# Row gathers of the expert phase on the Pool queue: unrolled and fed straight from the index tables, with some waits of the attention loop moved or removed

A Trainium2 kernel in raw Bass, reviewed for correctness before it was run.

## The reference

~~~python
import numpy as np
import jax
import jax.numpy as jnp
def _softmax(x, axis=-1):
    return jax.nn.softmax(x, axis=axis)
def _gelu(x):
    return jax.nn.gelu(x, approximate=True)
def _silu(x):
    return jax.nn.silu(x)
def _sigmoid(x):
    return jax.nn.sigmoid(x)
def _layernorm(x, axis=-1, eps=1e-05):
    m = jnp.mean(x, axis=axis, keepdims=True)
    v = jnp.var(x, axis=axis, keepdims=True)
    return (x - m) / jnp.sqrt(v + eps)
def _scatter_add(tgt, idx, src, axis=0):
    return tgt.at[idx].add(src)
def _segment_sum(src, seg, n):
    return jax.ops.segment_sum(src, seg, n)
kernel_name = 'mk_xattn_ffn_d1_seqx_r4_51124d'
def setup_inputs(seed: int=0):
    np.random.seed(seed)
    _w = jnp.asarray
    def _rec_inputs():
        import jax
        import jax.numpy as jnp
        _rk = jax.random.key(seed)
        x = 7.22e-05 + 1 * jax.random.normal(jax.random.fold_in(_rk, 1), (2, 1024, 256), jnp.float32)
        _lenS = 1024 - jax.random.randint(jax.random.fold_in(_rk, 7), (2,), 0, max(1, 1024 // 4) + 1, jnp.int32)
        _lenS2 = 77 - jax.random.randint(jax.random.fold_in(_rk, 8), (2,), 0, max(1, 77 // 4) + 1, jnp.int32)
        _ctx_1024P = jax.random.normal(jax.random.fold_in(_rk, 11), (2, 16, 256), jnp.float32)
        _ctx_1024c = jax.random.dirichlet(jax.random.fold_in(_rk, 511), 0.3 * jnp.ones((16,), jnp.float32), (2, 77))
        _ctx_1024t = jnp.einsum('bsk,bkd->bsd', _ctx_1024c, _ctx_1024P)
        _ctx_1024t = _ctx_1024t * jax.lax.rsqrt(jnp.mean(jnp.square(_ctx_1024t)) + 1e-12) * 0.953939
        ctx_1024 = 4.13588e-05 + 0.999923 * (_ctx_1024t + 0.3 * jax.random.normal(jax.random.fold_in(_rk, 611), (2, 77, 256), jnp.float32))
        return (x, ctx_1024)
    x, ctx_1024 = _rec_inputs()
    def _L0_xattn_setup():
        import jax, jax.numpy as jnp
        import numpy as np
        N_HEAD = 16
        key = jax.random.key(seed)
        ks = jax.random.split(key, 5)
        b, l, d = (4, 512, 256)
        dh = d // N_HEAD
        return {'q': jax.random.normal(ks[0], (b, l, d), dtype=jnp.float32), 'kv': jax.random.normal(ks[1], (b, l, d), dtype=jnp.float32), 'Wq': jax.random.normal(ks[2], (d, d), dtype=jnp.float32) * 0.02, 'Wkv': jax.random.normal(ks[3], (2 * dh, d), dtype=jnp.float32) * 0.02, 'Wc': jax.random.normal(ks[4], (d, d), dtype=jnp.float32) * 0.02}
    _L0_xattn_all = _L0_xattn_setup()
    _L0_xattn_in = {k: v for k, v in _L0_xattn_all.items() if k in ('Wq', 'Wkv', 'Wc')}
    del _L0_xattn_all
    def _L0_ffn_setup():
        import jax, jax.numpy as jnp
        import numpy as np
        HIDDEN = 256
        INTER = 512
        NUM_EXPERTS = 8
        TOPK = 2
        STD = 0.02
        key = jax.random.key(seed)
        k1, k2, k3, k4 = jax.random.split(key, 4)
        return {'hidden_states': jax.random.normal(k1, (1, 512, HIDDEN), dtype=jnp.float32), 'w1': jax.random.normal(k2, (NUM_EXPERTS, 2 * INTER, HIDDEN), dtype=jnp.float32) * STD, 'w2': jax.random.normal(k3, (NUM_EXPERTS, HIDDEN, INTER), dtype=jnp.float32) * STD, 'router_w': jax.random.normal(k4, (NUM_EXPERTS, HIDDEN), dtype=jnp.float32) * STD}
    _L0_ffn_all = _L0_ffn_setup()
    _L0_ffn_in = {k: v for k, v in _L0_ffn_all.items() if k in ('w1', 'w2', 'router_w')}
    del _L0_ffn_all
    return {'x': x, 'ctx_1024': ctx_1024, 'L0_xattn_Wq': _L0_xattn_in['Wq'], 'L0_xattn_Wkv': _L0_xattn_in['Wkv'], 'L0_xattn_Wc': _L0_xattn_in['Wc'], 'L0_ffn_w1': _L0_ffn_in['w1'], 'L0_ffn_w2': _L0_ffn_in['w2'], 'L0_ffn_router_w': _L0_ffn_in['router_w']}
def reference(x, ctx_1024, L0_xattn_Wq, L0_xattn_Wkv, L0_xattn_Wc, L0_ffn_w1, L0_ffn_w2, L0_ffn_router_w):
    import jax
    import jax.numpy as jnp
    def _L0_xattn_ref(q, kv, Wq, Wkv, Wc):
        import jax, jax.numpy as jnp
        import numpy as np
        N_HEAD = 16
        b, l, d = q.shape
        h = N_HEAD
        dh = d // h
        qp = jnp.einsum('bld,ed->ble', q, Wq)
        scores = jnp.einsum('bld,bmd->blm', qp, kv)
        idx = jnp.argmax(scores, axis=-1)
        mem = jnp.take_along_axis(kv, idx[..., None], axis=1)
        mkv = jnp.einsum('bld,ed->ble', mem, Wkv)
        mk, mv = jnp.split(mkv, 2, axis=-1)
        qh = qp.reshape(b, l, h, dh).transpose(0, 2, 1, 3)
        scale = 1.0 / np.sqrt(dh).astype(np.float32)
        logits = jnp.einsum('bhld,bmd->bhlm', qh, mk) * scale
        attn = jax.nn.softmax(logits, axis=-1)
        out = jnp.einsum('bhlm,bmd->bhld', attn, mv)
        out = out.transpose(0, 2, 1, 3).reshape(b, l, d)
        return jnp.einsum('bld,ed->ble', out, Wc)
    def _L0_ffn_ref(hidden_states, w1, w2, router_w):
        import jax, jax.numpy as jnp
        import numpy as np
        HIDDEN = 256
        INTER = 512
        NUM_EXPERTS = 8
        TOPK = 2
        STD = 0.02
        orig_shape = hidden_states.shape
        dtype = hidden_states.dtype
        x = hidden_states.reshape(-1, orig_shape[-1])
        E = w1.shape[0]
        gating = x @ router_w.T
        probs = jax.nn.softmax(gating.astype(jnp.float32), axis=-1)
        topk_w, sel = jax.lax.top_k(probs, TOPK)
        topk_w = topk_w.astype(dtype)
        combine = (jax.nn.one_hot(sel, E, dtype=dtype) * topk_w[..., None]).sum(axis=1)
        h = jnp.einsum('td,eid->tei', x, w1)
        gate = jax.nn.silu(h[..., :INTER])
        y = h[..., INTER:] * gate
        out = jnp.einsum('tei,ehi,te->th', y, w2, combine)
        return out.reshape(orig_shape)
    x = x + _L0_xattn_ref(_layernorm(x, axis=-1), ctx_1024, L0_xattn_Wq, L0_xattn_Wkv, L0_xattn_Wc)
    x = x + _L0_ffn_ref(_layernorm(x, axis=-1), L0_ffn_w1, L0_ffn_w2, L0_ffn_router_w)
    return x
_drawn_inputs = setup_inputs
def setup_inputs(seed=0):
    import zlib
    import numpy as np
    out = dict(_drawn_inputs(seed))
    spreads = {}
    factors = {'L0_xattn_Wq': 8.0, 'L0_ffn_w1': 8.0, 'L0_ffn_w2': 8.0, 'L0_ffn_router_w': 8.0}
    for name, (base, spread) in spreads.items():
        noise = np.random.default_rng([zlib.crc32(name.encode()), seed]).standard_normal(out[name].shape)
        drawn = base * np.exp(spread * noise) if base else spread * noise
        out[name] = jnp.asarray(drawn.astype(out[name].dtype))
    for name, factor in factors.items():
        out[name] = (out[name] * factor).astype(out[name].dtype)
    return out
~~~

## The kernel before

This version passed the check below.

Parts that the change does not touch are left out, as marked.

~~~python
from contextlib import ExitStack
import concourse.bass as bass
from concourse import mybir
F32 = mybir.dt.float32
F32R = mybir.dt.float32r
F16 = mybir.dt.float16
BF16 = mybir.dt.bfloat16
I32 = mybir.dt.int32
U32 = mybir.dt.uint32
ALU = mybir.AluOpType
ACT = mybir.ActivationFunctionType
AX = mybir.AxisListType
ds = bass.ds
P = 128
D = 256
DC = D // P
B = 2
S = 1024
TB = S // P
T = B * TB
HT = TB // 2
NK = 77
H = 16
DH = D // H
NP = H // 2
HS = P // 2
UH = DH + 1
WG = D + NK
E = 8
FI = 512
FC = FI // P
BLK = 2 * S * B // P + E - 1
GR = 3
SCALE = 0.25
MASK = -1e30
EPS = 1e-5
assert BLK % GR == 0 and DH ** -0.5 == SCALE
HI_A, LO_A, ONE, HI_B = 0, DH, 2 * DH, 3 * DH
def build(nc, x, ctxT, Wq, WqT, WkvT, WcT, routerT, w1T, w2T, out):
    xn2_rows = nc.dram_tensor("xn2_rows", [T * P, D], F32).ap()
    y_rows = nc.dram_tensor("y_rows", [BLK * P, D], F32).ap()
    with ExitStack() as ctx:
        def sb(name, shape, dt=F32):
            return ctx.enter_context(nc.sbuf_tensor(name, shape, dt))
        def sem(name):
            return ctx.enter_context(nc.semaphore(name))
        ps = ctx.enter_context(nc.psum_tensor("ps", [P, 8, 512], F32))
# ... lines 48 to 64 left out
        X = sb("X", [P, T, D])
        CT = sb("CT", [P, DC, B * NK])
        WQ = sb("WQ", [P, DC, D])
        WGT = sb("WGT", [P, B, DC, WG])
        WKV = sb("WKV", [P, DC, 2 * DH])
        WC = sb("WC", [P, DC, D])
        RT = sb("RT", [P, DC, E])
# ... lines 72 to 100 left out
        f1 = sb("f1", [P, T])
        f2 = sb("f2", [P, T])
        eq = sb("eq", [P, T, E])
        o1 = sb("o1", [P, T, E])
        o2 = sb("o2", [P, T, E])
        lm = sb("lm", [P, T, E])
        ex = sb("ex", [P, T, E])
        sme = sb("sme", [P, T])
        wt = sb("wt", [P, 2, T])
        cnt = sb("cnt", [P, T, E], BF16)
        ce = sb("ce", [P, E, T])
        nb = sb("nb", [P, E])
        cum = sb("cum", [P, E, E])
        end = sb("end", [P, E])
        base = sb("base", [P, E])
        slf = sb("slf", [P, T, E])
        pick = sb("pick", [P, T, E])
        slot = sb("slot", [P, 2, T])
        sloti = sb("sloti", [P, 2 * T], I32)
        bki = sb("bki", [P, 2 * T], I32)
        rmi = sb("rmi", [P, 2 * T], I32)
        bkh = sb("bkh", [P, 2 * T], F16)
        rmf = sb("rmf", [P, 2 * T])
        asel = sb("asel", [P, 4, P], F16)
        ebf = sb("ebf", [P, BLK])
        eb = sb("eb", [P, BLK], I32)
        idx = sb("idx", [P, BLK], U32)
        W1 = sb("W1", [P, E, DC, 2 * FI])
        W2 = sb("W2", [P, E, FC, D])
        ixs = [sb(f"ixs{j}", [P, 1], U32) for j in range(GR)]
        six = [sb(f"six{j}", [P, 1], U32) for j in range(4)]
        pT1 = pT[:].rearrange("p n q -> p (n q)")
        sc = pT1[:, 0:TB * NK].rearrange("p (t n) -> p t n", n=NK)
        nh = 2 * T * BLK // 2
        bsel = pT1[:, 0:nh].bitcast(F16).rearrange("p (t b) -> p t b", b=BLK)
        bval = pT1[:, nh:2 * nh].bitcast(F16).rearrange("p (t b) -> p t b", b=BLK)
        ebc = pT1[:, 2 * nh:2 * nh + BLK * E].rearrange("p (b e) -> p b e", e=E)
        yT = pT1[:, 0:FI].rearrange("p (c q) -> p c q", c=FC)
        xn = on
        xT = oT
        qs1 = qs[:].rearrange("p s h w -> p (s h w)")
        xg = xn2
        xgT = qs1[:, 0:D].rearrange("p (c q) -> p c q", c=DC)
        sg = qs1[:, D:D + FI]
        yb = qs1[:, D + FI:D + 2 * FI]
        ob = oT[:].rearrange("p t c q -> p t (c q)")
        ya = on
        acc = WQ
        x_in = [sem(f"x_in{i}") for i in range(B)]
        wts_in = sem("wts_in")
        expw_in = sem("expw_in")
        iotas = sem("iotas")
        consts = sem("consts")
        ln_st = sem("ln_st")
        ln_mv = sem("ln_mv")
        ln_v = sem("ln_v")
        ln_r = sem("ln_r")
        g_mm = sem("g_mm")
        g_out = sem("g_out")
        kv_mm = sem("kv_mm")
# ... lines 161 to 182 left out
        mT_ok = sem("mT_ok")
        l2_mm = sem("l2_mm")
        ex_ok = sem("ex_ok")
        pv_mm = sem("pv_mm")
        rd_ok = sem("rd_ok")
        on_ok = sem("on_ok")
        o_tr = sem("o_tr")
        oT_ok = sem("oT_ok")
        wc_mm = sem("wc_mm")
        x2_ok = sem("x2_ok")
        st2_ok = sem("st2_ok")
        mv2_ok = sem("mv2_ok")
        v2_ok = sem("v2_ok")
        rs2_ok = sem("rs2_ok")
        xn2_ok = sem("xn2_ok")
        xn2_out = sem("xn2_out")
        x2_tr = sem("x2_tr")
        x2T_ok = sem("x2T_ok")
        r_mm = sem("r_mm")
        rl_ok = sem("rl_ok")
        rt = sem("rt")
        lm_ok = sem("lm_ok")
        exr_ok = sem("exr_ok")
        cnt_b = sem("cnt_b")
        pre_mm = sem("pre_mm")
        asel_ok = sem("asel_ok")
        asel_used = sem("asel_used")
        idx_ok = sem("idx_ok")
        eb_ok = sem("eb_ok")
        six_ok = sem("six_ok")
        ix_ok = sem("ix_ok")
        g_in = [sem(f"g_in{j}") for j in range(GR)]
        gx_tr = sem("gx_tr")
        gxT_ok = sem("gxT_ok")
        h_mm = sem("h_mm")
        sg_ok = sem("sg_ok")
        y_ok = sem("y_ok")
        y_tr = sem("y_tr")
        yT_ok = sem("yT_ok")
        o_mm = sem("o_mm")
        ob_ok = sem("ob_ok")
        ob_out = [sem(f"ob_out{j}") for j in range(GR)]
        y_in = [sem(f"y_in{j}") for j in range(4)]
        acc_a = sem("acc_a")
        acc_ok = sem("acc_ok")
        out_st = [sem(f"out_st{j}") for j in range(2)]
        block = ctx.enter_context(nc.Block())
        @block.sync
        def _(sp):
            sp.dma_start(X[:, 0:TB, :], x[0:S, :].rearrange("(t p) d -> p t d", p=P)).then_inc(x_in[0], 16)
            sp.dma_start(CT[:], ctxT.rearrange("(c p) n -> p c n", p=P)).then_inc(wts_in, 16)
            sp.dma_start(WQ[:], Wq.rearrange("(c p) n -> p c n", p=P)).then_inc(wts_in, 16)
            sp.dma_start(WKV[:], WkvT.rearrange("(c p) n -> p c n", p=P)).then_inc(wts_in, 16)
            for b in range(B):
                sp.dma_start(WGT[:, b, :, 0:D], WqT.rearrange("(c p) n -> p c n", p=P)).then_inc(wts_in, 16)
            sp.dma_start(WC[:], WcT.rearrange("(c p) n -> p c n", p=P)).then_inc(wts_in, 16)
            sp.dma_start(RT[:], routerT.rearrange("(c p) n -> p c n", p=P)).then_inc(wts_in, 16)
            sp.dma_start(X[:, TB:T, :], x[S:2 * S, :].rearrange("(t p) d -> p t d", p=P)).then_inc(x_in[1], 16)
            for e in range(E):
                sp.dma_start(W1[:, e], w1T[e].rearrange("(c p) n -> p c n", p=P)).then_inc(expw_in, 16)
                sp.dma_start(W2[:, e], w2T[e].rearrange("(c p) n -> p c n", p=P)).then_inc(expw_in, 16)
            with sp.Fori(0, B) as b:
                for s in range(2):
                    sp.wait_ge(xn2_ok, b * 8 + (4 * s + 4))
                    sp.dma_start(xn2_rows[ds(b * S + s * HT * P, HT * P), :].rearrange("(t p) d -> p t d", p=P),
                                 xn2[:]).then_inc(xn2_out, 16)
            with sp.Fori(0, BLK // GR) as i:
                for j in range(GR):
                    sp.wait_ge(ob_ok, i * GR + (j + 1))
                    sp.dma_start(y_rows[ds(i * (GR * P) + j * P, P), :], ob[:, j, :]).then_inc(ob_out[j], 16)
            with sp.Fori(0, T // 2) as i:
                for j in range(2):
                    sp.wait_ge(acc_ok, i * 2 + (j + 1))
                    sp.dma_start(out[ds(i * (2 * P) + j * P, P), :], acc[:, j, :]).then_inc(out_st[j], 16)
            for j in range(2):
                sp.wait_ge(out_st[j], 16 * (T // 2))
        @block.gpsimd
        def _(pool):
            def iota(t, pattern, mult=0, start=0):
                pool.iota(t, pattern=pattern, base=start, channel_multiplier=mult,
                          allow_small_or_imprecise_dtypes=True).then_inc(iotas, 1)
            iota(iota_f[:], [[1, P]])
            iota(iota_p[:], [[0, 1]], 1)
            iota(iota_h[:], [[1, P]])
            iota(blk_h[:], [[1, BLK]])
            iota(blk_f[:], [[1, BLK]])
            iota(tok_h[:], [[P, T]], 1)
            iota(k128[:], [[P, T]])
            iota(desc[:], [[-1, NK]], 0, NK)
            iota(desc_e[:], [[-1, E]], 0, E)
            iota(cum[:], [[1, E], [-1, E]])
            pool.memset(half[:], -0.5).then_inc(iotas, 1)
            pool.wait_ge(iotas, 11)
            pool.wait_ge(ln_v, 1)
            pool.tensor_tensor(rs[:], rs[:], half[:], ALU.pow).then_inc(ln_r, 1)
            with pool.Fori(0, B) as b:
                for s in range(2):
                    pool.wait_ge(v2_ok, b * 2 + (s + 1))
                    pool.tensor_tensor(rs2[:], rs2[:], half[:, 0:HT], ALU.pow).then_inc(rs2_ok, 1)
            pool.wait_ge(idx_ok, 1)
            pool.wait_ge(xn2_out, 16 * 2 * B)
            def gather(i, first):
                for j in range(GR):
                    b = i * GR + j
                    if not first:
                        pool.wait_ge(g_in[j], i * 16)
                        pool.wait_ge(gx_tr, b - (GR - 1))
                    pool.tensor_copy(ixs[j][:], idx[:, ds(b, 1)])
                    pool.drain()
                    pool.indirect_dma_start(out=xg[:, j, :], out_offset=None, in_=xn2_rows,
                                            in_offset=bass.IndirectOffsetOnAxis(ap=ixs[j][:, 0:1], axis=0)
                                            ).then_inc(g_in[j], 16)
            gather(0, True)
            with pool.Fori(1, BLK // GR) as i:
                gather(i, False)
            for j in range(GR):
                pool.wait_ge(ob_out[j], 16 * (BLK // GR))
            def collect(i, first):
                for j in range(2):
                    t = i * 2 + j
                    for k in range(2):
                        n = 2 * j + k
                        if not first:
                            pool.wait_ge(y_in[n], i * 16)
                            pool.wait_ge(acc_ok, t - 1)
                        pool.tensor_copy(six[n][:], sloti[:, ds(t + k * T, 1)].bitcast(U32))
                        pool.drain()
                        pool.indirect_dma_start(out=ya[:, n, :], out_offset=None, in_=y_rows,
                                                in_offset=bass.IndirectOffsetOnAxis(ap=six[n][:, 0:1], axis=0)
                                                ).then_inc(y_in[n], 16)
            collect(0, True)
            with pool.Fori(1, T // 2) as i:
                collect(i, False)
        @block.scalar
        def _(act):
            act.wait_ge(wts_in, 16 * 7)
            act.wait_ge(g_mm, 1)
            for b in range(B):
                act.copy(WGT[:, b, :, D:WG],
                         ps[:, 0, 0:2 * B * NK].rearrange("p (c b n) -> p c b n", c=DC, b=B)[:, :, b, :]
                         ).then_inc(g_out, 1)
            act.wait_ge(ks_tr, 1)
            act.copy(bd0[:], ps[:, 2, 0:4 * P].rearrange("p (b n) -> p b n", b=2 * B)[:, :, 0:NK]
                     .rearrange("p (b o) n -> p b o n", b=B)).then_inc(bd0_ok, 1)
            with act.Fori(0, B) as b:
                for t in range(TB + 1):
                    if t < TB:
                        act.wait_ge(x_tr, b * TB + (t + 1))
                        act.copy(xT[:, t % 2], ps[:, 0, 0:D].rearrange("p (c q) -> p c q", c=DC)).then_inc(xT_ok, 1)
                    if t >= 1:
                        u = t - 1
                        act.wait_ge(q_mm, b * TB + (u + 1))
                        act.copy(qs[:, u % 2].rearrange("p h (c w) -> p h c w", w=DH)[:, :, 0:4:3, :].bitcast(F32R),
                                 ps[:, 1 + u % 2, 0:D].rearrange("p (h w) -> p h w", w=DH).unsqueeze(2)
                                 .broadcast_to([P, H, 2, DH])).then_inc(q_hi, 1)
                    if t >= 2:
                        u = t - 2
                        act.wait_ge(q_tr, b * 2 * TB + (2 * u + 1))
                        act.copy(qT[:, 0:4, u * P:(u + 1) * P],
                                 ps[:, 3 + 2 * (u % 2), :].rearrange("p (n q) -> p n q", q=P)).then_inc(qTa_ok, 1)
                act.wait_ge(q_tr, b * 2 * TB + (2 * TB - 1))
                act.copy(qT[:, 0:4, (TB - 1) * P:TB * P],
# ... lines 345 to 364 left out
            act.activation(ex[:], lm[:], ACT.Exp).then_inc(exr_ok, 1)
            def step(i, first):
                for j in range(GR):
                    b = i * GR + j
                    act.wait_ge(gx_tr, b + 1)
                    act.copy(xgT[:].rearrange("p c q -> p (c q)"), ps[:, 2, 0:D]).then_inc(gxT_ok, 1)
                    if not (first and j == 0):
                        store(b - 1, (j - 1) % GR, i if j else i - 1, first)
                    act.wait_ge(h_mm, b + 1)
                    act.activation(sg[:], ps[:, 0, :], ACT.Silu).then_inc(sg_ok, 1)
            def store(b, j, i, first):
                act.wait_ge(o_mm, b + 1)
                if not first:
                    act.wait_ge(ob_out[j], i * 16)
                act.copy(ob[:, j, :], ps[:, 4, 0:D]).then_inc(ob_ok, 1)
            step(0, True)
            with act.Fori(1, BLK // GR) as i:
                step(i, False)
            store(BLK - 1, GR - 1, BLK // GR - 1, False)
        @block.vector
        def _(dve):
            dve.wait_ge(iotas, 11)
            dve.tensor_scalar(ident[:], iota_f[:], iota_p[:, 0:1], None, ALU.is_equal).then_inc(consts, 1)
            dve.tensor_scalar(tri[:], iota_f[:], iota_p[:, 0:1], None, ALU.is_gt).then_inc(consts, 1)
            dve.memset(ones[:], 1.0).then_inc(consts, 1)
            dve.tensor_scalar(sel_e[:], iota_p[:], float(ONE), None, ALU.is_equal).then_inc(consts, 1)
            dve.tensor_scalar(sel_o[:], iota_p[:], float(HS + ONE), None, ALU.is_equal).then_inc(consts, 1)
            dve.tensor_scalar(neg[:], iota_f[:, 0:H], iota_p[:, 0:1], -1.0, ALU.is_equal, ALU.mult).then_inc(consts, 1)
            dve.tensor_scalar(lt8[:], cum[:], 0.0, None, ALU.is_ge).then_inc(consts, 1)
            dve.memset(ks[:], 0.0).then_inc(consts, 1)
            dve.memset(qs[:], 0.0).then_inc(consts, 1)
# ... lines 396 to 406 left out
            dve.wait_ge(ln_mv, T)
            dve.tensor_scalar(rs[:], mv[:, :, 1], EPS, None, ALU.add).then_inc(ln_v, 1)
            dve.wait_ge(kv_mm, 1)
            kv = ps[0:NK, 1, 0:B * 2 * DH].rearrange("p (b n) -> p b n", b=B)
            for b in range(B):
                for o in range(2):
                    for at in (HI_A, LO_A):
                        dve.tensor_scalar(ks[:, b, o, o * HS + at:o * HS + at + DH].bitcast(F32R),
                                          kv[:, b, 0:DH], SCALE, None, ALU.mult).then_inc(ks_hi, 1)
            dve.tensor_copy(mvb[:], kv[:, :, DH:2 * DH]).then_inc(ks_ok, 1)
            dve.wait_ge(ks_hi, 4 * B)
# ... lines 418 to 425 left out
            with dve.Fori(0, B) as b:
                for t in range(TB + 2):
                    if t < TB:
                        if t >= 2:
                            dve.wait_ge(x_tr, b * TB + (t - 1))
                        dve.tensor_scalar(xn[:, t % 2, :], X[:, ds(b * TB + t, 1), :].rearrange("p a d -> p (a d)"),
                                          mv[:, ds(b * TB + t, 1), 0], rs[:, ds(b * TB + t, 1)],
                                          ALU.subtract, ALU.mult).then_inc(xn_ok, 1)
                    if 1 <= t <= TB:
# ... lines 435 to 464 left out
                for o, sel in enumerate((sel_e, sel_o)):
                    dve.scalar_tensor_tensor(bd[:, o * NK:(o + 1) * NK], bias[:], sel[:, 0:1],
                                             bd0[:, ds(b, 1), o * NK:(o + 1) * NK].rearrange("p a n -> p (a n)"),
                                             ALU.mult, ALU.add).then_inc(bd_ok, 1)
                dve.tensor_scalar(vc[:, 0:DH], mvb[:, ds(b, 1), :].rearrange("p a n -> p (a n)"), cc[:, 0:1], None,
                                  ALU.mult).then_inc(bd_ok, 1)
                dve.tensor_copy(vc[:, DH:UH], cc[:]).then_inc(bd_ok, 1)
# ... lines 472 to 477 left out
                                      AX.X, ALU.max).then_inc(mx_ok, 1)
                for s in range(2):
                    dve.wait_ge(pv_mm, b * 2 * H + (s + 1) * H)
                    for i in range(HT):
                        dve.reciprocal(rden[:, i, :], ps[:, 3 + i, 0:H * UH].rearrange("p (h w) -> p h w", w=UH)[:, :, DH]
                                       ).then_inc(rd_ok, 1)
                    for i in range(HT):
                        dve.wait_ge(rd_ok, b * 8 + (4 * s + i + 1))
                        dve.tensor_tensor(on[:, i, :].rearrange("p (h w) -> p h w", w=DH),
                                          ps[:, 3 + i, 0:H * UH].rearrange("p (h w) -> p h w", w=UH)[:, :, 0:DH],
                                          rden[:, i, :].unsqueeze(2).broadcast_to([P, H, DH]), ALU.mult
                                          ).then_inc(on_ok, 1)
                    for g in range(2):
                        dve.wait_ge(wc_mm, b * 4 + (2 * s + g + 1))
                        xv = X[:, ds(b * TB + (4 * s + 2 * g), 2), :]
                        dve.tensor_tensor(xv, xv, ps[:, (2, 7)[g], :].rearrange("p (t d) -> p t d", d=D), ALU.add
                                          ).then_inc(x2_ok, 1)
                    dve.wait_ge(ln_r, 1)
                    dve.wait_ge(x2_ok, b * 4 + (2 * s + 2))
                    for i in range(HT):
                        dve.bn_stats(st2[:, i, :], X[:, ds(b * TB + (4 * s + i), 1), :].rearrange("p a d -> p (a d)")
                                     ).then_inc(st2_ok, 1)
                    for i in range(HT):
                        dve.wait_ge(ln_r, 1)
                        dve.wait_ge(st2_ok, b * 8 + (4 * s + i + 1))
                        dve.bn_aggr(mv2[:, i, :], st2[:, i, :]).then_inc(mv2_ok, 1)
                    dve.wait_ge(mv2_ok, b * 8 + (4 * s + 4))
                    dve.tensor_scalar(rs2[:], mv2[:, :, 1], EPS, None, ALU.add).then_inc(v2_ok, 1)
                    dve.wait_ge(rs2_ok, b * 2 + (s + 1))
                    dve.wait_ge(xn2_out, b * 32 + 16 * s)
                    for i in range(HT):
                        dve.tensor_scalar(xn2[:, i, :], X[:, ds(b * TB + (4 * s + i), 1), :].rearrange("p a d -> p (a d)"),
                                          mv2[:, i, 0:1], rs2[:, i:i + 1], ALU.subtract, ALU.mult).then_inc(xn2_ok, 1)
                    dve.wait_ge(r_mm, b * 2 + (s + 1))
                    dve.tensor_copy(rl[:, ds(b * TB + 4 * s, HT), :], ps[:, 2, 0:HT * E].rearrange("p (t e) -> p t e", e=E)
                                    ).then_inc(rl_ok, 1)
            links = [0]
            def link(ins):
                links[0] += 1
                ins.then_inc(rt, 1)
                dve.wait_ge(rt, links[0])
            def wide(a):
                return a.unsqueeze(2).broadcast_to([P, T, E])
            dve.wait_ge(rl_ok, 2 * B)
            dese = desc_e[:].unsqueeze(1).broadcast_to([P, T, E])
            link(dve.tensor_reduce(r1[:], rl[:], AX.X, ALU.max))
            dve.tensor_tensor(lm[:], rl[:], wide(r1[:]), ALU.subtract).then_inc(lm_ok, 1)
            link(dve.tensor_tensor(eq[:], rl[:], wide(r1[:]), ALU.is_equal))
            link(dve.tensor_tensor(eq[:], eq[:], dese, ALU.mult))
            link(dve.tensor_reduce(f1[:], eq[:], AX.X, ALU.max))
            link(dve.tensor_tensor(o1[:], eq[:], wide(f1[:]), ALU.is_equal))
            link(dve.scalar_tensor_tensor(rl[:], o1[:], -1e38, rl[:], ALU.mult, ALU.add))
            link(dve.tensor_reduce(r2[:], rl[:], AX.X, ALU.max))
            link(dve.tensor_tensor(eq[:], rl[:], wide(r2[:]), ALU.is_equal))
            link(dve.tensor_tensor(eq[:], eq[:], dese, ALU.mult))
            link(dve.tensor_reduce(f2[:], eq[:], AX.X, ALU.max))
            link(dve.tensor_tensor(o2[:], eq[:], wide(f2[:]), ALU.is_equal))
            dve.tensor_tensor(cnt[:], o1[:], o2[:], ALU.add).then_inc(cnt_b, 1)
            dve.wait_ge(exr_ok, 1)
            link(dve.tensor_reduce(sme[:], ex[:], AX.X, ALU.add))
            link(dve.reciprocal(wt[:, 0, :], sme[:]))
            link(dve.tensor_tensor(ex[:], ex[:], o2[:], ALU.mult))
            link(dve.tensor_reduce(sme[:], ex[:], AX.X, ALU.add))
            link(dve.tensor_tensor(wt[:, 1, :], sme[:], wt[:, 0, :], ALU.mult))
            dve.wait_ge(pre_mm, 1)
            link(dve.tensor_tensor(ce[:], ps[:, 1, 0:E].unsqueeze(2).broadcast_to([P, E, T]),
# ... lines 544 to 547 left out
            link(dve.tensor_tensor(base[:], end[:], nb[:], ALU.subtract))
            link(dve.tensor_scalar(base[:], base[:], float(P), None, ALU.mult))
            link(dve.tensor_tensor(slf[:], ps[:, 0, 0:T * E].rearrange("p (t e) -> p t e", e=E),
                                   base[:].unsqueeze(1).broadcast_to([P, T, E]), ALU.add))
            for k, o in enumerate((o1, o2)):
                link(dve.tensor_tensor(pick[:], slf[:], o[:], ALU.mult))
                link(dve.tensor_reduce(slot[:, k, :], pick[:], AX.X, ALU.add))
            link(dve.tensor_copy(sloti[:], slot[:].rearrange("p k t -> p (k t)")))
            link(dve.tensor_scalar(bki[:], sloti[:], 7, None, ALU.logical_shift_right))
            link(dve.tensor_scalar(rmi[:], sloti[:], P - 1, None, ALU.bitwise_and))
            link(dve.tensor_copy(bkh[:], bki[:]))
            link(dve.tensor_copy(rmf[:], rmi[:]))
            link(dve.tensor_tensor(bsel[:], blk_h[:].unsqueeze(1).broadcast_to([P, 2 * T, BLK]),
                                   bkh[:].unsqueeze(2).broadcast_to([P, 2 * T, BLK]), ALU.is_equal))
            for k in range(2):
                link(dve.tensor_tensor(bval[:, k * T:(k + 1) * T, :], bsel[:, k * T:(k + 1) * T, :],
                                       tok_h[:].unsqueeze(2).broadcast_to([P, T, BLK]), ALU.mult))
            def spread(i, first):
                for j in range(4):
                    if not first:
                        dve.wait_ge(asel_used, i * 4 + (j - 3))
                    dve.tensor_scalar(asel[:, j, :], iota_h[:], rmf[:, ds(i * 4 + j, 1)], None, ALU.is_equal
                                      ).then_inc(asel_ok, 1)
            spread(0, True)
            with dve.Fori(1, 2 * T // 4) as i:
                spread(i, False)
            link(dve.tensor_tensor(ebc[:], blk_f[:].unsqueeze(2).broadcast_to([P, BLK, E]),
                                   end[:].unsqueeze(1).broadcast_to([P, BLK, E]), ALU.is_ge))
            link(dve.tensor_reduce(ebf[:], ebc[:], AX.X, ALU.add))
            dve.tensor_scalar(eb[:], ebf[:], float(E - 1), None, ALU.min).then_inc(eb_ok, 1)
            dve.wait_ge(asel_used, 2 * T)
            dve.tensor_copy(idx[:], ps[:, 2, 0:BLK]).then_inc(idx_ok, 1)
            def step(i):
                for j in range(GR):
                    b = i * GR + j
                    dve.wait_ge(sg_ok, b + 1)
                    dve.tensor_tensor(yb[:], sg[:], ps[:, 1, :], ALU.mult).then_inc(y_ok, 1)
                    dve.wait_ge(y_tr, b + 1)
                    dve.tensor_copy(yT[:].rearrange("p c q -> p (c q)"), ps[:, 3, :]).then_inc(yT_ok, 1)
            with dve.Fori(0, BLK // GR) as i:
                step(i)
            def combine(i, first):
                for j in range(2):
                    t = i * 2 + j
                    if not first:
                        dve.wait_ge(out_st[j], i * 16)
                    dve.wait_ge(y_in[2 * j], i * 16 + 16)
                    dve.scalar_tensor_tensor(acc[:, j, :], ya[:, 2 * j, :], wt[:, 0, ds(t, 1)],
                                             X[:, ds(t, 1), :].rearrange("p a d -> p (a d)"), ALU.mult, ALU.add
                                             ).then_inc(acc_a, 1)
                    dve.wait_ge(y_in[2 * j + 1], i * 16 + 16)
                    dve.wait_ge(acc_a, t + 1)
                    dve.scalar_tensor_tensor(acc[:, j, :], ya[:, 2 * j + 1, :], wt[:, 1, ds(t, 1)], acc[:, j, :],
                                             ALU.mult, ALU.add).then_inc(acc_ok, 1)
            combine(0, True)
            with dve.Fori(1, T // 2) as i:
                combine(i, False)
        @block.tensor
        def _(pe):
# ... lines 607 to 621 left out
            mm.then_inc(ks_tr, 1)
            pe.wait_ge(g_out, B)
            pe.wait_ge(bd0_ok, 1)
            with pe.Fori(0, B) as b:
                def turn_x(t):
                    pe.wait_ge(xn_ok, b * TB + (t + 1))
                    for c in range(DC):
                        mm = pe.transpose(ps[:, 0, c * P:(c + 1) * P], xn[:, t % 2, c * P:(c + 1) * P], ident[:])
                    mm.then_inc(x_tr, 1)
                def project(t):
                    pe.wait_ge(xT_ok, b * TB + (t + 1))
                    if t >= 2:
                        pe.wait_ge(sc_ok, b * TB + (t - 1))
                    for c in range(DC):
                        mm = pe.matmul(ps[:, 1 + t % 2, 0:WG], xT[:, t % 2, c, :],
                                       WGT[:, ds(b, 1), c, :].rearrange("p a n -> p (a n)"),
                                       start=(c == 0), stop=(c == DC - 1))
                    mm.then_inc(q_mm, 1)
                def turn_q(t):
                    pe.wait_ge(q_lo, b * TB + (t + 1))
                    if t >= 2:
                        pe.wait_ge(qTa_ok, b * TB + (t - 1))
                        pe.wait_ge(qTb_ok, b * TB + (t - 1))
                    for g in range(2):
                        for n in range(4):
                            a = 2 * (4 * g + n)
                            mm = pe.transpose(ps[:, 3 + 2 * (t % 2) + g, n * P:(n + 1) * P],
                                              qs[:, t % 2, a:a + 2, :].rearrange("p h w -> p (h w)"), ident[:])
                        mm.then_inc(q_tr, 1)
                pe.wait_ge(rl_ok, b * 2)
                turn_x(0)
                for t in range(TB):
                    project(t)
                    if t + 1 < TB:
                        turn_x(t + 1)
                    turn_q(t)
                pe.wait_ge(oh_ok, b + 1)
                for t in range(TB):
                    pe.matmul(ps[:, 0, 0:NK], ones[:], oh[:, t, :], start=(t == 0), stop=(t == TB - 1))
                for t in range(TB):
                    mm = pe.matmul(ps[0:NK, 7, 0:1], oh[:, t, :], ones[:, 0:1], start=(t == 0), stop=(t == TB - 1))
                mm.then_inc(cnt_mm, 1)
                pe.wait_ge(bd_ok, b * 4 + 4)
                pe.wait_ge(qTa_ok, b * TB + TB)
                pe.wait_ge(qTb_ok, b * TB + TB)
                for u in range(2 * TB):
                    t, g = divmod(u, 2)
                    k = 1 + 2 * (u % 3)
                    if u >= 3:
                        pe.wait_ge(mx_ok, b * 2 * TB + (u - 2))
                    for n in range(4):
                        mm = pe.matmul(ps[:, k + n // 2, (n % 2) * 2 * NK:(n % 2 + 1) * 2 * NK],
                                       qT[:, 4 * g + n, t * P:(t + 1) * P], bd[:], start=True, stop=True)
                    mm.then_inc(l1_mm, 1)
                for s in range(2):
                    pe.wait_ge(mx_ok, b * 2 * TB + (TB * (s + 1)))
                    if s == 1:
                        pe.wait_ge(mT_ok, b * 2 + 1)
                    for i in range(HT):
                        mm = pe.transpose(ps[:, 7, i * P:(i + 1) * P], mx[:, s, i * H:i * H + P], ident[:])
                    mm.then_inc(mx_tr, 1)
                pe.wait_ge(mx_ok, b * 2 * TB + 2 * TB)
                def logits(n):
                    s, h = divmod(n, H)
                    if n >= 3:
                        pe.wait_ge(ex_ok, b * 2 * H + (n - 2))
                    pe.matmul(ps[0:NK, n % 3, :], bd[:, (h % 2) * NK:(h % 2 + 1) * NK],
                              qT[:, h // 2, s * 512:(s + 1) * 512], start=True, stop=False)
                    pe.matmul(ps[0:NK, n % 3, :], neg[:, h:h + 1].broadcast_to([P, NK]), mT[:, s, :], start=False, stop=True
                              ).then_inc(l2_mm, 1)
                def sums(n):
                    s, h = divmod(n, H)
                    pe.wait_ge(ex_ok, b * 2 * H + (n + 1))
                    for i in range(HT):
                        mm = pe.matmul(ps[:, 3 + i, h * UH:(h + 1) * UH], pT[0:NK, n % 4, i * P:(i + 1) * P], vc[:],
                                       start=True, stop=True)
                    mm.then_inc(pv_mm, 1)
                for s in range(2):
# ... lines 700 to 733 left out
                    mm.then_inc(r_mm, 1)
                    pe.wait_ge(rl_ok, b * 2 + (s + 1))
            pe.wait_ge(cnt_b, 1)
            pe.matmul(ps[:, 0, 0:T * E], tri[:], cnt[:].rearrange("p t e -> p (t e)"), start=True, stop=False)
            for t in range(T - 1):
                pe.matmul(ps[:, 0, (t + 1) * E:T * E].rearrange("p (t e) -> p t e", e=E), ones[:],
                          cnt[:, t, :].unsqueeze(1).broadcast_to([P, T - 1 - t, E]), start=False, stop=(t == T - 2))
            for t in range(T):
                mm = pe.matmul(ps[:, 1, 0:E], ones[:], cnt[:, t, :], start=(t == 0), stop=(t == T - 1))
# ... lines 743 to 749 left out
            pe.wait_ge(idx_ok, 1)
            def turn_rows(j, value):
                pe.wait_ge(g_in[j], value)
                for c in range(DC):
                    mm = pe.transpose(ps[:, 2, c * P:(c + 1) * P], xg[:, j, c * P:(c + 1) * P], ident[:])
                mm.then_inc(gx_tr, 1)
            def inner(b, e):
                pe.wait_ge(gxT_ok, b + 1)
                for f in range(2):
                    for c in range(DC):
                        mm = pe.matmul(ps[:, f, :], xgT[:, c, :],
                                       W1[:, ds(e, 1), c, f * FI:(f + 1) * FI].rearrange("p a n -> p (a n)"),
                                       start=(c == 0), stop=(c == DC - 1))
                mm.then_inc(h_mm, 1)
            def outer(b, e):
                pe.wait_ge(yT_ok, b + 1)
                for c in range(FC):
                    mm = pe.matmul(ps[:, 4, 0:D], yT[:, c, :], W2[:, ds(e, 1), c, :].rearrange("p a n -> p (a n)"),
                                   start=(c == 0), stop=(c == FC - 1))
                mm.then_inc(o_mm, 1)
            def turn_y(b):
                pe.wait_ge(y_ok, b + 1)
                for c in range(FC):
                    mm = pe.transpose(ps[:, 3, c * P:(c + 1) * P], yb[:, c * P:(c + 1) * P], ident[:])
                mm.then_inc(y_tr, 1)
            def expert(b):
                return pe.value_load(eb[0:1, ds(b, 1)], min_val=0, max_val=E - 1)
            def step(i, first, last):
                for j in range(GR):
                    b = i * GR + j
                    inner(b, expert(b))
                    if not (last and j == GR - 1):
                        turn_rows((j + 1) % GR, i * 16 + (16 if j < GR - 1 else 32))
                    if not (first and j == 0):
                        e = expert(b - 1)
                        if not (first and j == 1):
                            pe.wait_ge(ob_ok, b - 1)
                        outer(b - 1, e)
                    turn_y(b)
            turn_rows(0, 16)
            step(0, True, False)
            with pe.Fori(1, BLK // GR - 1) as i:
                step(i, False, False)
            step(BLK // GR - 1, False, True)
            e = expert(BLK - 1)
            pe.wait_ge(ob_ok, BLK - 1)
            outer(BLK - 1, e)
def kernel(x, ctx_1024, L0_xattn_Wq, L0_xattn_Wkv, L0_xattn_Wc, L0_ffn_w1, L0_ffn_w2, L0_ffn_router_w):
    import numpy as np
    from concourse import bacc
    from concourse.bass_utils import run_bass_kernel_spmd
    nc = bacc.Bacc("TRN2", target_bir_lowering=False, num_devices=1)
    laid = {
        "x": np.asarray(x).reshape(B * S, D),
# ... lines 804 to 813 left out
    for name, a in laid.items():
        arrays[f"in_{name}"] = np.ascontiguousarray(a)
        args[name] = nc.dram_tensor(f"in_{name}", a.shape, mybir.dt.from_np(a.dtype), kind="ExternalInput").ap()
    args["out"] = nc.dram_tensor("out_x", [B * S, D], F32, kind="ExternalOutput").ap()
# ... lines 818 to 821 left out
~~~

## The change

The two indirect-DMA loops on GpSimd are unrolled in Python so that each gather takes its offsets from a fixed column of `idx` or `sloti`. That removes the staging tiles `ixs` and `six`, a copy and a drain per gather, and the Pool waits on `g_in` and `y_in` that the consumers' semaphores already imply. In the attention loop the wait on `xn2_out` moves to the end of each half. The PE wait on `rl_ok` at the head of each batch is dropped, because the tail of the previous trip already makes it.

~~~diff
--- before.py
+++ after.py
@@ -126,10 +126,8 @@
         eb = sb("eb", [P, BLK], I32)
         idx = sb("idx", [P, BLK], U32)
         W1 = sb("W1", [P, E, DC, 2 * FI])
         W2 = sb("W2", [P, E, FC, D])
-        ixs = [sb(f"ixs{j}", [P, 1], U32) for j in range(GR)]
-        six = [sb(f"six{j}", [P, 1], U32) for j in range(4)]
         pT1 = pT[:].rearrange("p n q -> p (n q)")
         sc = pT1[:, 0:TB * NK].rearrange("p (t n) -> p t n", n=NK)
         nh = 2 * T * BLK // 2
         bsel = pT1[:, 0:nh].bitcast(F16).rearrange("p (t b) -> p t b", b=BLK)
@@ -208,10 +206,8 @@
         asel_ok = sem("asel_ok")
         asel_used = sem("asel_used")
         idx_ok = sem("idx_ok")
         eb_ok = sem("eb_ok")
-        six_ok = sem("six_ok")
-        ix_ok = sem("ix_ok")
         g_in = [sem(f"g_in{j}") for j in range(GR)]
         gx_tr = sem("gx_tr")
         gxT_ok = sem("gxT_ok")
         h_mm = sem("h_mm")
@@ -280,40 +276,26 @@
                     pool.wait_ge(v2_ok, b * 2 + (s + 1))
                     pool.tensor_tensor(rs2[:], rs2[:], half[:, 0:HT], ALU.pow).then_inc(rs2_ok, 1)
             pool.wait_ge(idx_ok, 1)
             pool.wait_ge(xn2_out, 16 * 2 * B)
-            def gather(i, first):
-                for j in range(GR):
-                    b = i * GR + j
-                    if not first:
-                        pool.wait_ge(g_in[j], i * 16)
-                        pool.wait_ge(gx_tr, b - (GR - 1))
-                    pool.tensor_copy(ixs[j][:], idx[:, ds(b, 1)])
-                    pool.drain()
-                    pool.indirect_dma_start(out=xg[:, j, :], out_offset=None, in_=xn2_rows,
-                                            in_offset=bass.IndirectOffsetOnAxis(ap=ixs[j][:, 0:1], axis=0)
-                                            ).then_inc(g_in[j], 16)
-            gather(0, True)
-            with pool.Fori(1, BLK // GR) as i:
-                gather(i, False)
+            for b in range(BLK):
+                if b >= GR:
+                    pool.wait_ge(gx_tr, b - GR + 1)
+                pool.indirect_dma_start(out=xg[:, b % GR, :], out_offset=None, in_=xn2_rows,
+                                        in_offset=bass.IndirectOffsetOnAxis(ap=idx[:, b:b + 1], axis=0)
+                                        ).then_inc(g_in[b % GR], 16)
             for j in range(GR):
                 pool.wait_ge(ob_out[j], 16 * (BLK // GR))
-            def collect(i, first):
-                for j in range(2):
-                    t = i * 2 + j
-                    for k in range(2):
-                        n = 2 * j + k
-                        if not first:
-                            pool.wait_ge(y_in[n], i * 16)
-                            pool.wait_ge(acc_ok, t - 1)
-                        pool.tensor_copy(six[n][:], sloti[:, ds(t + k * T, 1)].bitcast(U32))
-                        pool.drain()
-                        pool.indirect_dma_start(out=ya[:, n, :], out_offset=None, in_=y_rows,
-                                                in_offset=bass.IndirectOffsetOnAxis(ap=six[n][:, 0:1], axis=0)
-                                                ).then_inc(y_in[n], 16)
-            collect(0, True)
-            with pool.Fori(1, T // 2) as i:
-                collect(i, False)
+            for t in range(T):
+                for k in range(2):
+                    n = (2 * t + k) % 4
+                    if t >= 2:
+                        pool.wait_ge(acc_ok, t - 1)
+                    at = k * T + t
+                    pool.indirect_dma_start(out=ya[:, n, :], out_offset=None, in_=y_rows,
+                                            in_offset=bass.IndirectOffsetOnAxis(
+                                                ap=sloti[:, at:at + 1].bitcast(U32), axis=0)
+                                            ).then_inc(y_in[n], 16)
         @block.scalar
         def _(act):
             act.wait_ge(wts_in, 16 * 7)
             act.wait_ge(g_mm, 1)
@@ -503,15 +485,15 @@
                         dve.bn_aggr(mv2[:, i, :], st2[:, i, :]).then_inc(mv2_ok, 1)
                     dve.wait_ge(mv2_ok, b * 8 + (4 * s + 4))
                     dve.tensor_scalar(rs2[:], mv2[:, :, 1], EPS, None, ALU.add).then_inc(v2_ok, 1)
                     dve.wait_ge(rs2_ok, b * 2 + (s + 1))
-                    dve.wait_ge(xn2_out, b * 32 + 16 * s)
                     for i in range(HT):
                         dve.tensor_scalar(xn2[:, i, :], X[:, ds(b * TB + (4 * s + i), 1), :].rearrange("p a d -> p (a d)"),
                                           mv2[:, i, 0:1], rs2[:, i:i + 1], ALU.subtract, ALU.mult).then_inc(xn2_ok, 1)
                     dve.wait_ge(r_mm, b * 2 + (s + 1))
                     dve.tensor_copy(rl[:, ds(b * TB + 4 * s, HT), :], ps[:, 2, 0:HT * E].rearrange("p (t e) -> p t e", e=E)
                                     ).then_inc(rl_ok, 1)
+                    dve.wait_ge(xn2_out, b * 32 + 16 * (s + 1))
             links = [0]
             def link(ins):
                 links[0] += 1
                 ins.then_inc(rt, 1)
@@ -647,9 +629,8 @@
                             a = 2 * (4 * g + n)
                             mm = pe.transpose(ps[:, 3 + 2 * (t % 2) + g, n * P:(n + 1) * P],
                                               qs[:, t % 2, a:a + 2, :].rearrange("p h w -> p (h w)"), ident[:])
                         mm.then_inc(q_tr, 1)
-                pe.wait_ge(rl_ok, b * 2)
                 turn_x(0)
                 for t in range(TB):
                     project(t)
                     if t + 1 < TB:
~~~

## The check

The check is the build for the chip, then a run in the instruction-level simulator with its race detector on. The run must end, and the outputs must be finite and agree with the reference within bounds. The ways it can end:

A. it passes
B. a data race: two accesses to the same memory (SBUF, PSUM or DRAM) that nothing orders, a PSUM bank conflict among them
C. a semaphore race: a wait that different increments can meet, or an increment or clear that is not ordered with a wait and can change what the wait sees
D. deadlock or hang: instructions wait on each other for ever, whether the build finds the cycle, the simulator stops, or the run times out
E. NaN or inf turns up in an output or on the way
F. wrong values: finite, but they differ from the reference by more than the check allows
G. a read of memory that was never written or still holds another tile's data, or an access out of bounds
H. the build refuses the kernel: no space, an operand or instruction that the hardware rules do not allow, or a check of the builder such as low-precision accumulation
I. the chip stops the program with an error

## The review, before the run

Ranked by risk.

**1. Reuse of `xg` without the Pool wait on `g_in`.**
- Gather b writes `xg[:, b % GR, :]` after `pool.wait_ge(gx_tr, b - GR + 1)`. For b=3 the wait is `gx_tr` >= 1, and for b=38 it is 36.
- PE raises `gx_tr` to b-2 only after transposing block b-3. `turn_rows` begins with `pe.wait_ge(g_in[j], value)`.
- The chain is therefore DMA b-3 landed, PE wait, transpose, `gx_tr`, Pool, DMA b. It orders write after write and write after read.
- It also keeps two DMAs from being in flight on one `g_in[j]`. PE's wait for 16(i+1) can be met only by DMAs that have landed.
- The passing version already uses this indirect form: SP reissues on `ob_out[j]` without waiting on it, because ACT does.
- Counts: BLK = 32+7 = 39, so each of three slots receives 13 increments of 16. PE's last wait is 12·16+16 = 208. No deadlock: gathers 0..2 need no `gx_tr`.

**2. Reuse of `ya`.**
- `n = (2 * t + k) % 4` gives slots 0,1 for even t and 2,3 for odd t, matching `ya[:, 2 * j]` and `ya[:, 2 * j + 1]`.
- For t >= 2 Pool waits `acc_ok` >= t-1, so `combine` of t-2 has finished. Its second operation waits for both `y_in` semaphores and `acc_a`, so both reads of the slot pair and both earlier DMAs are done.
- Each `y_in[n]` gets 8 increments of 16, and DVE's last wait is 7·16+16 = 128.

**3. Offsets read in place.**
- `idx` is written once, by the copy carrying `idx_ok`; Pool waits for `idx_ok` before its first gather. Nothing rewrites it, so late descriptor generation is harmless.
- `sloti` is written once, through `link`, which waits on `rt` well before `idx_ok`.
- The dropped `pool.drain()` protected the Pool copies into `ixs` and `six`, which are gone.
- `idx[:, b:b + 1]` is a [128,1] uint32 column, 4-byte aligned, with partitions from dim 0. `sloti[:, at:at + 1].bitcast(U32)` keeps the element size.
- `at = k * T + t` agrees with `p k t -> p (k t)`. The maximum is 31 of 32 columns.

**4. DRAM order.** `xn2_rows` is guarded by `pool.wait_ge(xn2_out, 16 * 2 * B)`, and `y_rows` by the three waits for 208 on `ob_out`. Both are unchanged.

**5. Moved `xn2_out` wait.**
- DVE used to wait for b·32+16s before writing `xn2`. It now waits for b·32+16(s+1) after each half: 16, 32, 48, 64.
- The next half's write therefore still follows the previous store. The first half needs nothing.
- SP's store needs only `xn2_ok` at b·8+4s+4, which DVE raises before this wait, so there is no cycle. The next store cannot be issued until DVE passes it.

**6. Removed PE wait.**
- `pe.wait_ge(rl_ok, b * 2)` was zero on trip 0 and 2 on trip 1.
- Trip 0 ends, at s=1, with `pe.wait_ge(rl_ok, b * 2 + (s + 1))`, which is 2. Bank 2 is therefore read out before `project(1)` writes it in the next batch.

**7. Leftovers.** `six_ok` and `ix_ok` have no use in the shown code, and no shown line names `ixs` or `six` now. SBUF use shrinks. Numerics are unchanged, since the same rows are gathered.

The place deserving least trust is the indirect DMA reading an offset column inside a wider tile, together with reliance on `gx_tr` and `acc_ok` to imply DMA completion. Both hold on the lines above.

Chances: A 93%, B 2%, C 1.5%, D 0.5%, E 0.3%, F 1%, G 0.4%, H 1%, I 0.3%.

Forecast: A

## The result

The version passed the check.

## Which parts matter

Each of these was run through the same check:

- the change without its part at lines 212 to 213 (from `six_ok = sem("six_ok")`) of the kernel before: passed the check
- the change without its part at lines 507 to 507 (from `dve.wait_ge(xn2_out, b * 32 + 16 * s)`) of the kernel before: passed the check

## Why

The change removes orderings that were stated twice, and those that served the staging copies, which are gone. Each one that remains can be followed through a consumer.

**Gather slots.** `xg` has GR = 3 slots.
- The Pool no longer waits on `g_in`. Before gather b it waits `pool.wait_ge(gx_tr, b - GR + 1)`, which is b-2. That count is reached once blocks 0 to b-3 have been transposed, and b-3 is the last user of the slot.
- PE raises `gx_tr` only after `pe.wait_ge(g_in[j], value)`, so the older DMA has landed and has been read.
- Only one DMA is ever in flight per `g_in[j]`. This is what lets PE's wait for a multiple of 16 identify one DMA. The Trainium skill's DMA page warns that two in-flight DMAs sharing a semaphore can fill each other's count.
- With 39 blocks, each slot collects 13 × 16 = 208, which is PE's last value.
- A bound of b - GR would allow gather 3 to start with no block transposed (not run).

**Collect slots.** `ya` has four slots, used as a pair per t.
- `pool.wait_ge(acc_ok, t - 1)` holds until the combine of t-2 is done. That combine waited on both `y_in` semaphores of the pair.
- Each slot collects 8 × 16 = 128, and DVE's last wait is 7·16 + 16 = 128.
- A bound of t-2 would let a DMA overwrite rows still being read (not run).

**Offsets in place.**
- `ixs` and `six` were rewritten every few gathers, so each rewrite had to be kept apart from the DMA that still used the tile. `idx` and `sloti` are not rewritten while the gathers run, so no such hazard remains.
- DVE writes `sloti` earlier in its own stream through `link`, which waits for each result. The `idx` copy carries `idx_ok`, and `pool.wait_ge(idx_ok, 1)` covers both.
- The drain went together with the copies it followed. Keeping a copy and dropping its drain would have left the DMA's read of the offsets unordered with that write (not run).
- `at = k * T + t` matches `rearrange("p k t -> p (k t)")`. Writing 2 * t + k instead would fetch finite but wrong rows (not run).

**Aliases.** `xg = xn2` and `ya = on`. Because of the first, the unchanged `pool.wait_ge(xn2_out, 16 * 2 * B)` guards the SBUF source of SP's stores as well as the DRAM rows. It was kept, although DVE's new wait for 64, which comes ahead of `idx_ok`, now implies the same order.

**`xn2_out` on DVE.** The old wait before a half was b·32 + 16·s. The new wait after the preceding half is the same number: 16, 32 and 48 ahead of the second, third and fourth halves, and 64 at the end. SP's store needs only `xn2_ok`, raised earlier in the same half, so no cycle forms. The run that left the removal at line 507 out also passed, which fits that wait being redundant beside the new one. Had the new line said 16 * s, the next half could have overwritten `xn2` under a store in flight (not run).

**`rl_ok` on PE.** The dropped `pe.wait_ge(rl_ok, b * 2)` asked for 0 on the first trip and 2 on the second. The first trip already ends at s = 1 with `pe.wait_ge(rl_ok, b * 2 + (s + 1))`, which is 2. PE therefore cannot reach `project(1)`, which writes bank 2, before DVE has copied the router logits out of that bank.

**What is not settled.** The other run with a part left out kept only the declarations `six_ok` and `ix_ok`. No run restored the `g_in` or `y_in` waits, the staging tiles or the `rl_ok` wait separately. Their redundancy rests on the code and on the pass of the whole. Whether the change is faster is not shown.

## On a chip

The simulator pass does not show how the chip's descriptor generation reads offsets from one column of a wider tile; nothing shown settles that. The skill's SBUF page says a DVE instruction with two SBUF inputs contends with a GpSimd instruction that reads SBUF. Both `scalar_tensor_tensor` steps of `combine` have two SBUF inputs, so the Pool gathers into `ya` may be delayed on a chip, though the order that the semaphores give does not depend on timing.

## The review in hindsight

The forecast was right. The deciding step was the chain "DMA b-3 landed, PE wait, transpose, `gx_tr`, Pool, DMA b", together with its counterpart through `acc_ok`. Both turn a dropped DMA wait into one implied by a consumer, and the counts 208 and 128 closed them. The same method settled the `xn2_out` and `rl_ok` edits, where the old and new wait values were compared trip by trip.

One real gap is that point 4 treats `pool.wait_ge(xn2_out, 16 * 2 * B)` only as a guard for the DRAM rows. Because of `xg = xn2`, the same wait also keeps the first gathers from overwriting the SBUF source of SP's stores. The review did not follow the aliases `xg = xn2` and `ya = on` back to their earlier users. The outcome does not change, since that wait is untouched and the `idx_ok` chain now also includes DVE's wait for 64 on `xn2_out`.

## What to carry to other kernels

When a producer's own wait on its DMA semaphore is removed, look for a consumer that waits for the full count and whose last reading instruction raises, on completion, the semaphore the producer does wait on. Check with numbers that the bound names the last user of the same slot, and that no two DMAs in flight share a semaphore whose waits have to tell them apart. When a wait moves across a loop boundary, write out its value for every trip and compare it with the value required at the next write.
